# Reordering the prologue that transposes and projects the first four gathered edge groups, with four transpose banks and an earlier start for the first group's edge matmuls

A Trainium2 kernel in raw Bass, reviewed for correctness before it was run.

## The reference

~~~python
import numpy as np
import jax
import jax.numpy as jnp
def _softmax(x, axis=-1):
    return jax.nn.softmax(x, axis=axis)
def _gelu(x):
    return jax.nn.gelu(x, approximate=True)
def _silu(x):
    return jax.nn.silu(x)
def _sigmoid(x):
    return jax.nn.sigmoid(x)
def _layernorm(x, axis=-1, eps=1e-05):
    m = jnp.mean(x, axis=axis, keepdims=True)
    v = jnp.var(x, axis=axis, keepdims=True)
    return (x - m) / jnp.sqrt(v + eps)
def _scatter_add(tgt, idx, src, axis=0):
    return tgt.at[idx].add(src)
def _segment_sum(src, seg, n):
    return jax.ops.segment_sum(src, seg, n)
kernel_name = 'mk_gnn_resnorm_d1_gnn_r8_0db782'
def setup_inputs(seed: int=0):
    np.random.seed(seed)
    _w = jnp.asarray
    def _rec_inputs():
        import jax
        import jax.numpy as jnp
        _gk = jax.random.key(seed)
        x = -0.0001006 + 1 * jax.random.normal(jax.random.fold_in(_gk, 1), (6250, 96), jnp.float32)
        src = jax.random.randint(jax.random.fold_in(_gk, 2), (100000,), 0, 6250, jnp.int32)
        dst = jax.random.randint(jax.random.fold_in(_gk, 3), (100000,), 0, 6250, jnp.int32)
        _o = jnp.argsort(dst, stable=True)
        src = src[_o]
        dst = dst[_o]
        edge_attr_96 = 5.93493e-05 + 1.00006 * jax.random.normal(jax.random.fold_in(_gk, 11), (100000, 96), jnp.float32)
        return (x, src, dst, edge_attr_96)
    x, src, dst, edge_attr_96 = _rec_inputs()
    def _L0_gnn_setup():
        import jax, jax.numpy as jnp
        import numpy as np
        N_NODES = 6250
        N_EDGES = 100000
        IN_DIM = 96
        NUM_HEADS = 8
        HEAD_DIM = IN_DIM // NUM_HEADS
        key = jax.random.key(seed)
        ks = jax.random.split(key, 11)
        s = 1.0 / np.sqrt(IN_DIM)
        return {'x': jax.random.normal(ks[0], (N_NODES, IN_DIM), dtype=jnp.float32), 'edge_index': jax.random.randint(ks[1], (2, N_EDGES), 0, N_NODES, dtype=jnp.int64), 'edge_attr': jax.random.normal(ks[2], (N_EDGES, IN_DIM), dtype=jnp.float32), 'Wq': jax.random.normal(ks[3], (IN_DIM, IN_DIM), dtype=jnp.float32) * s, 'bq': jax.random.normal(ks[4], (IN_DIM,), dtype=jnp.float32) * s, 'Wk': jax.random.normal(ks[5], (IN_DIM, IN_DIM), dtype=jnp.float32) * s, 'bk': jax.random.normal(ks[6], (IN_DIM,), dtype=jnp.float32) * s, 'We': jax.random.normal(ks[7], (IN_DIM, IN_DIM), dtype=jnp.float32) * s, 'be': jax.random.normal(ks[8], (IN_DIM,), dtype=jnp.float32) * s, 'Wv': jax.random.normal(ks[9], (IN_DIM, IN_DIM), dtype=jnp.float32) * s, 'bv': jax.random.normal(ks[10], (IN_DIM,), dtype=jnp.float32) * s}
    _L0_gnn_all = _L0_gnn_setup()
    _L0_gnn_in = {k: v for k, v in _L0_gnn_all.items() if k in ('Wq', 'bq', 'Wk', 'bk', 'We', 'be', 'Wv', 'bv')}
    del _L0_gnn_all
    return {'x': x, 'src': src, 'dst': dst, 'edge_attr_96': edge_attr_96, 'L0_gnn_Wq': _L0_gnn_in['Wq'], 'L0_gnn_bq': _L0_gnn_in['bq'], 'L0_gnn_Wk': _L0_gnn_in['Wk'], 'L0_gnn_bk': _L0_gnn_in['bk'], 'L0_gnn_We': _L0_gnn_in['We'], 'L0_gnn_be': _L0_gnn_in['be'], 'L0_gnn_Wv': _L0_gnn_in['Wv'], 'L0_gnn_bv': _L0_gnn_in['bv']}
def reference(x, src, dst, edge_attr_96, L0_gnn_Wq, L0_gnn_bq, L0_gnn_Wk, L0_gnn_bk, L0_gnn_We, L0_gnn_be, L0_gnn_Wv, L0_gnn_bv):
    import jax
    import jax.numpy as jnp
    def _L0_gnn_ref(x, edge_index, edge_attr, Wq, bq, Wk, bk, We, be, Wv, bv):
        import jax, jax.numpy as jnp
        import numpy as np
        N_NODES = 6250
        N_EDGES = 100000
        IN_DIM = 96
        NUM_HEADS = 8
        HEAD_DIM = IN_DIM // NUM_HEADS
        N = x.shape[0]
        H, D = (NUM_HEADS, HEAD_DIM)
        Q_h = (x @ Wq + bq).reshape(N, H, D)
        K_h = (x @ Wk + bk).reshape(N, H, D)
        V_h = (x @ Wv + bv).reshape(N, H, D)
        E = (edge_attr @ We + be).reshape(-1, H, D)
        src_idx = edge_index[0]
        dst_idx = edge_index[1]
        src = K_h[src_idx]
        dest = Q_h[dst_idx]
        score = src * dest / jnp.sqrt(jnp.asarray(D, x.dtype))
        score = score * E
        score = jnp.exp(jnp.clip(score.sum(-1, keepdims=True), -5.0, 5.0))
        msg = V_h[src_idx] * score
        wV = jax.ops.segment_sum(msg, dst_idx, num_segments=N)
        Z = jax.ops.segment_sum(score, dst_idx, num_segments=N)
        h_out = wV / (Z + 1e-06)
        return h_out.reshape(N, H * D)
    edge_index = jnp.stack([src, dst])
    x = _layernorm(x + _L0_gnn_ref(x, edge_index, edge_attr_96, L0_gnn_Wq, L0_gnn_bq, L0_gnn_Wk, L0_gnn_bk, L0_gnn_We, L0_gnn_be, L0_gnn_Wv, L0_gnn_bv), axis=-1)
    return x
_drawn_inputs = setup_inputs
def setup_inputs(seed=0):
    import zlib
    import numpy as np
    out = dict(_drawn_inputs(seed))
    spreads = {}
    factors = {}
    for name, (base, spread) in spreads.items():
        noise = np.random.default_rng([zlib.crc32(name.encode()), seed]).standard_normal(out[name].shape)
        drawn = base * np.exp(spread * noise) if base else spread * noise
        out[name] = jnp.asarray(drawn.astype(out[name].dtype))
    for name, factor in factors.items():
        out[name] = (out[name] * factor).astype(out[name].dtype)
    return out
~~~

## The kernel before

This version passed the check below.

Parts that the change does not touch are left out, as marked.

~~~python
import concourse.bass as bass
from concourse import mybir
from contextlib import ExitStack
P = 128
N = 6250
E = 100000
D = 96
H = 8
HD = D // H
DA = D + 1
T = 8
GE = T * P
NG = -(-E // GE)
LAST_TILES = -(-E // P) - (NG - 1) * T
NW = -(-N // P)
NR = (NW + 1) * P
ML = D + H
EPS_Z = 1e-6
EPS_LN = 1e-5
U = 8
TURNS = (NG - U) // U
XG = 4
KV_CHUNKS = (4, 6, 10, 10, 8, 6, 4, 2)
Q_CHUNKS = (10, 10, 10, 10, 5, 5)
OT = NW
QB = 5
ZT = 10
MEAN_STEPS, OUT_STEPS = 5, 6
# ... lines 29 to 32 left out
def gnn_program(nc, xT, ones, xrows, src, dst_group, dst_tile, eaT, w_node, w_edge, out):
    f32, bf16, i32 = mybir.dt.float32, mybir.dt.bfloat16, mybir.dt.int32
    ALU, ACT, AX = mybir.AluOpType, mybir.ActivationFunctionType, mybir.AxisListType
    kv_table = nc.dram_tensor("kv_table", (NR, 2 * D), f32, kind="Internal").ap()
    q_table = nc.dram_tensor("q_table", (NR, 3 * D), bf16, kind="Internal").ap()
    rel_table = nc.dram_tensor("rel_table", (NG, GE), bf16, kind="Internal").ap()
    range_table = nc.dram_tensor("range_table", (NG, 2), f32, kind="Internal").ap()
    acc_table = nc.dram_tensor("acc_table", (NR, ML), f32, kind="Internal").ap()
    ctx = ExitStack()
    with ctx:
        def sb(name, shape, dt):
            return ctx.enter_context(nc.sbuf_tensor(name, shape, dt))
        def ps(name, shape, dt):
            return ctx.enter_context(nc.psum_tensor(name, shape, dt))
        sems = []
        def sem(name):
            sems.append(ctx.enter_context(nc.semaphore(name)))
            return sems[-1]
        wn = sb("wn", [DA, 3 * D], f32)
        we = sb("we", [DA, D], f32)
        xt = sb("xt", [P, NR], f32)
        kv = sb("kv", [P, U, T, 2 * D], f32)
        kv_stage = kv[:].rearrange("p s t f -> p (s t) f")[:, 0:NR // P]
        q_parts = sb("q_parts", [P, NR // P, 3, D], bf16)
        q_rest = sb("q_rest", [P, 2, QB, D], f32)
        zeros = sb("zeros", [P, ZT * ML], f32)
        xg = sb("xg", [P, XG, T, D], f32)
        identity = sb("identity", [P, P], f32)
        dstg = sb("dstg", [NG, GE], i32)
        dstp = sb("dstp", [P, NG * T], i32)
        dst_masked = sb("dst_masked", [NG, GE], f32)
        ranges = sb("ranges", [NG, 4], f32)
        ranges_all = sb("ranges_all", [P, NG, 2], f32)
        steps = sb("steps", [P, NG + 1], f32)
        checks = sb("checks", [P, 8], f32)
        base_all = sb("base_all", [P, NG], f32)
        base_int = sb("base_int", [P, NG], i32)
        left_int = sb("left_int", [P, 1], i32)
        window = sb("window", [P, 1], f32)
        rel_group = sb("rel_group", [NG, GE], bf16)
        rel_tile = sb("rel_tile", [P, NG * T], bf16)
        node_id = sb("node_id", [P, 1], f32)
        node_row = sb("node_row", [P, P], f32)
        idx = sb("idx", [P, U, T], i32)
        ea = sb("ea", [DA, 2, GE], f32)
        rel = sb("rel", [P, 4, GE], bf16)
        qwin = sb("qwin", [P, 2, 3, D], bf16)
        xwin = sb("xwin", [P, 4, D], f32)
        pick = sb("pick", [P, 2, GE], bf16)
        place = sb("place", [P, 2, T, P], f32)
        qk = sb("qk", [P, T, D], f32)
        qke = sb("qke", [P, T, D], f32)
        logit = sb("logit", [P, T * H], f32)
        clipped = sb("clipped", [P, 2, T * H], f32)
        msg = sb("msg", [P, 2, T, ML], f32)
        accw = sb("accw", [P, 2, ML], f32)
        rz = sb("rz", [P, 2, H], f32)
        hw = sb("hw", [P, D], f32)
        yw = sb("yw", [P, 2, D], f32)
        outw = sb("outw", [P, 2, D], f32)
        bn = sb("bn", [P, 6], f32)
        stat = sb("stat", [P, 8], f32)
        psE = ps("psE", [P, 2, 512], f32)
        psQ = ps("psQ", [P, 2, 512], f32)
        psA = ps("psA", [P, 2, 512], f32)
        psI = ps("psI", [P, 512], f32)
        psW = ps("psW", [P, 512], f32)
        ps_ids = psI[:, 0:P]
        ps_wt = psW[:, 0:T * H]
        kv_banks = [psE[:, 0], psE[:, 1], psA[:, 0], psA[:, 1]]
        turn_banks, conv_banks = [psE[:, 1], psA[:, 1]], [psA[:, 0], psW[:, :]]
        q_banks = [psQ[:, 0], psQ[:, 1], psW[:, :], psE[:, 0]]
        w_in, we_in, dst_in, ones_in = sem("w_in"), sem("we_in"), sem("dst_in"), sem("ones_in")
        xt_in = [sem(f"xt_in{c}") for c in range(len(KV_CHUNKS))]
        ids_made, ids_up, zero_set = sem("ids_made"), sem("ids_up"), sem("zero_set")
        kv_mm, kv_up, kv_out = sem("kv_mm"), sem("kv_up"), sem("kv_out")
        q_mm, q_hi, q_r, q_mid, q_up = sem("q_mm"), sem("q_hi"), sem("q_r"), sem("q_mid"), sem("q_up")
        q_out = sem("q_out")
        acc_zeroed = sem("acc_zeroed")
        range_up, range_out, range_in = sem("range_up"), sem("range_out"), sem("range_in")
        tables_chain, tables_up, rel_out = sem("tables_chain"), sem("tables_up"), sem("rel_out")
        idx_in = [sem(f"idx_in{i}") for i in range(U)]
        xg_in = [sem(f"xg_in{i}") for i in range(XG)]
        turned, turned_up, conv_mm, conv_up = sem("turned"), sem("turned_up"), sem("conv_mm"), sem("conv_up")
        kv_in = [sem(f"kv_in{i}") for i in range(U)]
        ea_in = [sem(f"ea_in{i}") for i in range(2)]
        rel_in = [sem(f"rel_in{i}") for i in range(4)]
        qwin_in = [sem(f"qwin_in{i}") for i in range(2)]
        xwin_in = [sem(f"xwin_in{i}") for i in range(4)]
        accw_in = [sem(f"accw_in{i}") for i in range(2)]
        accw_out = [sem(f"accw_out{i}") for i in range(2)]
        out_out = [sem(f"out_out{i}") for i in range(2)]
        e_done, q_done, sum_done = sem("e_done"), sem("q_done"), sem("sum_done")
        pick_done, place_done, qk_done, qke_done = sem("pick_done"), sem("place_done"), sem("qk_done"), sem("qke_done")
        logit_done, clip_done, msg_done, merge_done = sem("logit_done"), sem("clip_done"), sem("msg_done"), sem("merge_done")
        exp_done, wt_done = sem("exp_done"), sem("wt_done")
        mean_steps, out_steps, log_done, root_done, fin_done = sem("mean_steps"), sem("out_steps"), sem("log_done"), sem("root_done"), sem("fin_done")
        gathers_begun, outs_begun = sem("gathers_begun"), sem("outs_begun")
        def engine_turns(eng, body):
            for k in range(U):
                body(0, k, k)
            with eng.Fori(1, TURNS) as r:
                for k in range(U):
                    body(r, k, U + k)
            for at in range(TURNS * U, NG + 2):
                body(at // U, at % U, at)
        def edge_pass(first):
            def load_rel(eng, r, k):
                eng.dma_start(rel[:, k % 4], rel_table[bass.ds(U * r + k, 1), :].broadcast_to([P, GE])
                              ).then_inc(rel_in[k % 4], 16)
            def load_idx(eng, g):
                eng.dma_start(idx[:, g], src[g]).then_inc(idx_in[g], 16)
            def load_ea(eng, r, k):
                eng.dma_start(ea[0:D, k % 2], eaT[bass.ds(U * r + k, 1)].rearrange("o d e -> (o d) e")
                              ).then_inc(ea_in[k % 2], 16)
            def load_windows(eng, r, k):
                base = eng.value_load(base_int[0:1, bass.ds(U * r + k, 1)], min_val=0, max_val=NR - P)
                eng.dma_start(qwin[:, k % 2].rearrange("p s d -> p (s d)"), q_table[bass.ds(base, P), :]
                              ).then_inc(qwin_in[k % 2], 16)
                if first:
                    eng.dma_start(xwin[:, k % 4], xrows[bass.ds(base, P), :]).then_inc(xwin_in[k % 4], 16)
            with nc.Block() as block:
                @block.sync
                def _(sp):
                    if first:
                        sp.dma_start(wn[:], w_node).then_inc(w_in, 16)
                        for c, (tile, size) in enumerate(chunked(KV_CHUNKS)):
                            cols = slice(tile * P, (tile + size) * P)
                            sp.dma_start(xt[0:D, cols], xT[:, cols]).then_inc(xt_in[c], 16)
                            if c == 0:
                                sp.dma_start(xt[D:DA, :], ones).then_inc(ones_in, 16)
                            if c == 1:
                                sp.dma_start(dstg[:], dst_group).then_inc(dst_in, 16)
                                sp.dma_start(dstp[:], dst_tile).then_inc(dst_in, 16)
                        sp.dma_start(we[:], w_edge).then_inc(we_in, 16)
                        for s in range(2):
                            sp.dma_start(ea[D:DA, s], ones[:, 0:GE]).then_inc(we_in, 16)
                        for c, (tile, size) in enumerate(chunked(KV_CHUNKS)):
                            sp.wait_ge(kv_up, (tile + size) // 2)
                            sp.dma_start(kv_table[tile * P:(tile + size) * P, :].rearrange("(p t) f -> p t f", p=P),
                                         kv_stage[:, tile:tile + size]).then_inc(kv_out, 16)
# ... lines 174 to 186 left out
                    for g in range(2):
                        load_ea(sp, 0, g)
                    if first:
                        for tile, size in chunked(Q_CHUNKS):
                            sp.wait_ge(q_up, (tile + size) // QB)
# ... lines 192 to 195 left out
                    for g in range(2):
                        load_windows(sp, 0, g)
                    if first:
                        sp.wait_ge(zero_set, 1)
                        sp.dma_start(acc_table.rearrange("(p u t) f -> p u (t f)", p=P, t=ZT),
# ... lines 201 to 205 left out
                    def sums(r, k, at):
# ... lines 207 to 212 left out
                        if at + 1 < NG:
                            base = base_of(g + 1)
                            sp.wait_ge(accw_out[s], 16 * lap(r, k, 2))
                            sp.dma_start(accw[:, 1 - s], acc_table[bass.ds(base, P), :]
                                         ).then_inc(accw_in[1 - s], 16)
                        if first and at >= 2:
                            base = base_of(g - 2)
                            if at >= 3:
# ... lines 221 to 226 left out
                    for s in range(2):
                        sp.wait_ge(accw_out[s], 16 * ((NG - s + 1) // 2))
                        if first:
                            sp.wait_ge(out_out[s], 16 * ((NG - s + 1) // 2))
                @block.gpsimd
                def _(pool):
                    if first:
                        nc.gpsimd.iota(node_id[:], pattern=[[0, 1]], base=0, channel_multiplier=1,
                                       allow_small_or_imprecise_dtypes=True).then_inc(ids_made, 1)
                        nc.gpsimd.iota(node_row[:], pattern=[[1, P]], base=0, channel_multiplier=0,
                                       allow_small_or_imprecise_dtypes=True).then_inc(ids_made, 1)
                    def gathers(r, k, at):
                        if at >= NG:
                            return
                        g = U * r + k
                        if at >= U:
                            pool.wait_ge(msg_done, g - U + 1)
                        if first and at == XG:
                            pool.wait_ge(kv_out, 16 * len(KV_CHUNKS))
                        pool.wait_ge(idx_in[k], 16 * (r + 1))
                        pool.sem_inc(gathers_begun, 1)
                        for t in range(T if at < NG - 1 else LAST_TILES):
                            sources = bass.IndirectOffsetOnAxis(ap=idx[:, k, t:t + 1], axis=0)
                            if first and at < XG:
                                pool.indirect_dma_start(xg[:, k, t], None, xrows, sources).then_inc(xg_in[k], 16)
                            else:
                                pool.indirect_dma_start(kv[:, k, t], None, kv_table, sources
                                                        ).then_inc(kv_in[k], 16)
                    engine_turns(pool, gathers)
                    for s in range(U):
                        groups = len(range(s, NG, U)) - (1 if first and s < XG else 0)
                        missing = (T - LAST_TILES) if s == (NG - 1) % U else 0
                        pool.wait_ge(kv_in[s], 16 * (T * groups - missing))
                    if first:
                        for s in range(XG):
                            pool.wait_ge(xg_in[s], 16 * T)
                    nc.gpsimd.dma_reset()
                @block.tensor
                def _(pe):
                    if first:
                        pe.wait_ge(w_in, 16)
                        pe.wait_ge(ones_in, 16)
                        for c, (tile, size) in enumerate(chunked(KV_CHUNKS)):
                            pe.wait_ge(xt_in[c], 16)
                            nodes = xt[0:DA, tile * P:(tile + size) * P].rearrange("d (p t) -> d t p", t=size)
                            for t in range(0, size, 2):
                                n = (tile + t) // 2
                                if n >= 4:
                                    pe.wait_ge(kv_up, n - 3)
                                for j in range(2):
                                    last = nc.tensor.matmul(kv_banks[n % 4][:, j * 2 * D:(j + 1) * 2 * D],
                                                            nodes[:, t + j], wn[:, 0:2 * D],
                                                            start=True, stop=True)
                                last.then_inc(kv_mm, 1)
                        pe.wait_ge(kv_up, NR // P // 2)
                        for tile, size in chunked(Q_CHUNKS):
                            nodes = xt[0:DA, tile * P:(tile + size) * P].rearrange("d (p t) -> d t p", t=size)
                            for t in range(0, size, QB):
                                n = (tile + t) // QB
                                if n >= 4:
                                    pe.wait_ge(q_r, n - 3)
                                for j in range(QB):
                                    last = nc.tensor.matmul(q_banks[n % 4][:, j * D:(j + 1) * D],
                                                            nodes[:, t + j], wn[:, 2 * D:3 * D],
                                                            start=True, stop=True)
                                last.then_inc(q_mm, 1)
                        pe.wait_ge(we_in, 48)
                        pe.wait_ge(q_r, NR // P // QB)
                    def to_edges_q(r, k, at):
                        g = U * r + k
                        pe.wait_ge(qwin_in[k % 2], 16 * lap(r, k, 2))
                        pe.wait_ge(pick_done, g + 1)
                        if at >= 1:
                            pe.wait_ge(qk_done, g)
                        for t in range(T):
                            for s in range(3):
                                last = nc.tensor.matmul(
                                    psQ[:, t // 4, (t % 4) * D:(t % 4 + 1) * D],
                                    pick[:, k % 2, t * P:(t + 1) * P], qwin[:, k % 2, s],
                                    start=(s == 0), stop=(s == 2))
                        last.then_inc(q_done, 1)
                    def to_edges_e(r, k, at):
                        g = U * r + k
                        pe.wait_ge(ea_in[k % 2], 16 * lap(r, k, 2))
                        if at >= 1:
                            pe.wait_ge(qke_done, g)
                        for t in range(T):
                            last = nc.tensor.matmul(
                                psE[:, t // 4, (t % 4) * D:(t % 4 + 1) * D],
                                ea[:, k % 2, t * P:(t + 1) * P], we[:], start=True, stop=True)
                        last.then_inc(e_done, 1)
                    def products(r, k, at):
                        g = U * r + k
                        if at + 1 < NG:
                            to_edges_q(r, k + 1, at + 1)
                            to_edges_e(r, k + 1, at + 1)
                        if at < NG:
                            s = k % 2
                            pe.wait_ge(place_done, g + 1)
                            pe.wait_ge(wt_done, g + 1)
                            if at >= 2:
                                pe.wait_ge(merge_done, g - 1)
                            pe.wait_ge(msg_done, g + 1)
                            for t in range(T):
                                last = nc.tensor.matmul(psA[:, s, 0:ML], place[:, s, t], msg[:, s, t],
                                                        start=(t == 0), stop=(t == T - 1))
                            last.then_inc(sum_done, 1)
                    if first:
                        pe.wait_ge(ids_up, 2)
                        turned_x = xt[0:DA, 0:XG * GE].rearrange("d (g t e) -> d g t e", g=XG, t=T)
                        for g in range(XG):
                            pe.wait_ge(xg_in[g], 16 * T)
                            for b in range(2):
                                n = 2 * g + b
                                if n >= 2:
                                    pe.wait_ge(turned_up, n - 1)
                                for t in range(4):
                                    last = nc.tensor.transpose(turn_banks[b][0:D, t * P:(t + 1) * P],
                                                               xg[:, g, 4 * b + t], identity[:])
                                last.then_inc(turned, 1)
                            for b in range(T // 2):
                                n = T // 2 * g + b
                                if n >= 2:
                                    pe.wait_ge(conv_up, n - 1)
                                if b % 2 == 0:
                                    pe.wait_ge(turned_up, 2 * g + b // 2 + 1)
                                for j in range(2):
                                    last = nc.tensor.matmul(conv_banks[n % 2][:, j * 2 * D:(j + 1) * 2 * D],
                                                            turned_x[:, g, 2 * b + j], wn[:, 0:2 * D],
                                                            start=True, stop=True)
                                last.then_inc(conv_mm, 1)
                        pe.wait_ge(conv_up, T // 2 * XG)
                    to_edges_e(0, 0, 0)
                    to_edges_q(0, 0, 0)
                    engine_turns(pe, products)
                @block.scalar
                def _(act):
                    for g in range(XG):
                        load_idx(act, g)
                    if first:
                        nc.scalar.preload_act_table_set("natural_log_exp_and_others")
                        for n in range(NR // P // 2):
                            if 8 <= n < 8 + U - XG:
                                load_idx(act, n - 8 + XG)
                            act.wait_ge(kv_mm, n + 1)
                            nc.scalar.activation(
                                kv_stage[:, 2 * n:2 * n + 2],
                                kv_banks[n % 4][:, 0:4 * D].rearrange("p (j f) -> p j f", j=2), ACT.Copy
                            ).then_inc(kv_up, 1)
                    else:
                        for g in range(XG, U):
                            load_idx(act, g)
                    if first:
                        def leading(n):
                            act.wait_ge(q_mm, n + 1)
                            nc.scalar.activation(
                                q_parts[:, n * QB:(n + 1) * QB, 0],
                                q_banks[n % 4][:, 0:QB * D].rearrange("p (j f) -> p j f", j=QB), ACT.Copy,
                                scale=float(HD) ** -0.5).then_inc(q_hi, 1)
                        leading(0)
                        for n in range(NR // P // QB):
                            if n + 1 < NR // P // QB:
                                leading(n + 1)
                            act.wait_ge(q_r, n + 1)
                            nc.scalar.activation(q_parts[:, n * QB:(n + 1) * QB, 1], q_rest[:, n % 2],
                                                 ACT.Copy).then_inc(q_mid, 1)
                    if first:
                        act.wait_ge(kv_out, 16 * len(KV_CHUNKS))
                        for g in range(XG):
                            for b in range(2):
                                act.wait_ge(turned, 2 * g + b + 1)
                                cols = slice((2 * g + b) * 4 * P, (2 * g + b + 1) * 4 * P)
                                nc.scalar.activation(xt[0:D, cols], turn_banks[b][0:D, :], ACT.Copy
                                                     ).then_inc(turned_up, 1)
                            for b in range(T // 2):
                                n = T // 2 * g + b
                                act.wait_ge(conv_mm, n + 1)
                                nc.scalar.activation(
                                    kv[:, g, 2 * b:2 * b + 2],
                                    conv_banks[n % 2][:, 0:4 * D].rearrange("p (j f) -> p j f", j=2), ACT.Copy
                                ).then_inc(conv_up, 1)
                    def weights(r, k, at):
                        g = U * r + k
                        if first and at >= 2:
                            act.wait_ge(out_steps, OUT_STEPS * (g - 2) + 3)
                            nc.scalar.activation(stat[:, 3:4], stat[:, 2:3], ACT.Ln).then_inc(log_done, 1)
                            act.wait_ge(log_done, g - 1)
                            nc.scalar.activation(stat[:, 4:5], stat[:, 3:4], ACT.Exp, scale=-0.5
                                                 ).then_inc(root_done, 1)
                        if at < NG:
                            act.wait_ge(clip_done, g + 1)
                            if at >= 1:
                                act.wait_ge(msg_done, g)
                            nc.scalar.activation(ps_wt, clipped[:, k % 2], ACT.Exp).then_inc(exp_done, 1)
                            if at >= 2:
                                act.wait_ge(sum_done, g - 1)
                            nc.scalar.activation(msg[:, k % 2, :, D:ML],
                                                 clipped[:, k % 2].rearrange("p (t h) -> p t h", t=T),
                                                 ACT.Exp).then_inc(wt_done, 1)
                        if at + 3 < NG:
                            load_rel(act, r, k + 3)
                        if at + 2 < NG:
                            load_ea(act, r, k + 2)
                            load_windows(act, r, k + 2)
                        if at + U < NG:
                            act.dma_start(idx[:, k], src[bass.ds(g + U, 1)].rearrange("o p t -> (o p) t")
                                          ).then_inc(idx_in[k], 16)
                    engine_turns(act, weights)
                @block.vector
                def _(dve):
                    chained = [0]
                    def link(ins):
                        chained[0] += 1
                        ins.then_inc(tables_chain, 1)
                        dve.wait_ge(tables_chain, chained[0])
                    if first:
                        dve.wait_ge(ids_made, 2)
                        nc.vector.tensor_copy(ps_ids, node_row[:]).then_inc(ids_up, 1)
                        nc.vector.tensor_scalar(identity[:], node_row[:], node_id[:], None, ALU.is_equal
                                                ).then_inc(ids_up, 1)
                        nc.vector.memset(zeros[:], 0.0).then_inc(zero_set, 1)
                        dve.wait_ge(dst_in, 32)
                        nc.vector.tensor_reduce(ranges[:, 0:1], dstg[:], AX.X, ALU.min)
                        link(nc.vector.scalar_tensor_tensor(out=dst_masked[:], in0=dstg[:], scalar=float(N),
                                                            in1=dstg[:], op0=ALU.is_lt, op1=ALU.mult))
                        link(nc.vector.tensor_reduce(ranges[:, 2:3], dst_masked[:], AX.X, ALU.max))
                        nc.vector.tensor_tensor(ranges[:, 1:2], ranges[:, 2:3], ranges[:, 0:1],
                                                ALU.subtract).then_inc(range_up, 1)
                        dve.wait_ge(range_in, 16)
                        link(nc.vector.reduce_max(checks[:, 0:1], ranges_all[:, :, 1], AX.X))
                        link(nc.vector.tensor_scalar(checks[:, 1:2], checks[:, 0:1], float(P), None, ALU.is_lt))
                        nc.vector.tensor_scalar(base_all[:], ranges_all[:, :, 0], checks[:, 1:2], None, ALU.mult)
                        nc.vector.memset(window[:], 0.0)
                        link(nc.vector.tensor_scalar(ranges[:, 3:4], ranges[:, 0:1], checks[0:NG, 1:2], None,
                                                     ALU.mult))
                    else:
                        link(nc.vector.tensor_scalar(window[:], window[:], float(P), None, ALU.add))
                        nc.vector.tensor_scalar(base_all[:], base_all[:], 0.0, window[:], ALU.mult, ALU.add)
                        link(nc.vector.tensor_copy(ranges[:, 3:4], window[0:NG, :]))
                    nc.vector.tensor_copy(base_int[:], base_all[:])
                    nc.vector.tensor_scalar(rel_group[:], dstg[:], ranges[:, 3:4], None, ALU.subtract)
                    link(nc.vector.tensor_tensor(rel_tile[:].rearrange("p (g t) -> p g t", t=T),
                                                 dstp[:].rearrange("p (g t) -> p g t", t=T),
                                                 base_all[:].unsqueeze(2).broadcast_to([P, NG, T]),
                                                 ALU.subtract))
                    dve.sem_inc(tables_up, 1)
                    if first:
                        nc.vector.tensor_copy(steps[:, 0:1], base_all[:, 0:1])
                        nc.vector.tensor_tensor(steps[:, 1:NG], base_all[:, 1:NG], base_all[:, 0:NG - 1],
                                                ALU.subtract)
                        nc.vector.tensor_scalar(checks[:, 2:3], base_all[:, 0:1], 0.0, None, ALU.is_le)
# ... lines 478 to 519 left out
                    def merge(r, k, at):
                        s = k % 2
                        dve.wait_ge(accw_in[s], 16 * lap(r, k, 2))
                        dve.wait_ge(sum_done, U * r + k + 1)
                        nc.vector.tensor_tensor(accw[:, s], psA[:, s, 0:ML], accw[:, s],
                                                ALU.add).then_inc(merge_done, 1)
                    def mean_step(n, r, k, at):
                        if not first or not 0 <= at < NG:
                            return
                        g = U * r + k
# ... lines 530 to 548 left out
                    def out_step(n, r, k, at):
                        if not first or not 0 <= at < NG:
                            return
                        g = U * r + k
# ... lines 553 to 582 left out
                    def arithmetic(r, k, at):
# ... lines 584 to 596 left out
                        if at >= 1:
                            dve.wait_ge(qke_done, g)
                        if first and at < XG:
                            dve.wait_ge(conv_up, T // 2 * (k + 1))
                        else:
                            fills = r if first and k < XG else r + 1
                            dve.wait_ge(kv_in[k], 16 * (T * fills - (T - nt)))
                        nc.vector.tensor_tensor(
                            qk[:].rearrange("p (b t) d -> p b t d", b=2),
                            psQ[:, :, 0:4 * D].rearrange("p b (t d) -> p b t d", t=4),
                            kv[:, k, :, 0:D].rearrange("p (b t) d -> p b t d", b=2),
                            ALU.mult).then_inc(qk_done, 1)
                        out_step(0, *window_before)
# ... lines 610 to 613 left out
                        nc.vector.tensor_tensor(
                            qke[:].rearrange("p (b t) d -> p b t d", b=2),
                            psE[:, :, 0:4 * D].rearrange("p b (t d) -> p b t d", t=4),
                            qk[:].rearrange("p (b t) d -> p b t d", b=2), ALU.mult).then_inc(qke_done, 1)
                        out_step(1, *window_before)
# ... lines 619 to 639 left out
                        nc.vector.tensor_tensor(
                            msg[:, s, :, 0:D].rearrange("p t (h d) -> p t h d", h=H),
                            kv[:, k, :, D:2 * D].rearrange("p t (h d) -> p t h d", h=H),
                            ps_wt.rearrange("p (t h) -> p t h", t=T).unsqueeze(3)
                            .broadcast_to([P, T, H, HD]), ALU.mult).then_inc(msg_done, 1)
# ... lines 645 to 657 left out
        def all_outputs():
            hsum = q_parts[:].rearrange("p t s d -> p (t s d)").bitcast(f32)[:, 0:OT * ML]
            hsum = hsum.rearrange("p (t f) -> p t f", t=OT)
            rows = kv[:].rearrange("p s t f -> p (s t f)")
            xr = rows[:, 0:OT * D].rearrange("p (t f) -> p t f", t=OT)
            y = xt[:, 0:OT * D].rearrange("p (t f) -> p t f", t=OT)
            y2 = rows[:, OT * D:2 * OT * D].rearrange("p (t f) -> p t f", t=OT)
            rzs = rows[:, 2 * OT * D:2 * OT * D + OT * H].rearrange("p (t h) -> p t h", t=OT)
            st = dst_stats
            with nc.Block() as block:
# ... lines 668 to 674 left out
                @block.scalar
                def _(act):
                    act.wait_ge(log_done, 1)
                    nc.scalar.activation(y2, y, ACT.Square).then_inc(root_done, 1)
                    act.wait_ge(log_done, 2)
                    nc.scalar.activation(st[:, 3], st[:, 2], ACT.Sqrt).then_inc(root_done, 1)
                @block.vector
# ... lines 682 to 707 left out
        dst_stats = sb("dst_stats", [P, 5, OT], f32)
        edge_pass(True)
        left = nc.values_load(left_int[0:1, 0:1], min_val=0, max_val=2)
        with nc.If(left > 0):
# ... lines 712 to 717 left out
def kernel(x, src, dst, edge_attr_96, L0_gnn_Wq, L0_gnn_bq, L0_gnn_Wk, L0_gnn_bk, L0_gnn_We, L0_gnn_be,
# ... lines 719 to 728 left out
    xrows[:N] = x
    src_pad = np.zeros(NG * GE, src.dtype)
    src_pad[:E] = src
    dst_pad = np.full(NG * GE, N, dst.dtype)
    dst_pad[:E] = dst
    eaT = np.zeros((NG * GE, D), ea.dtype)
    eaT[:E] = ea
    arrays = {
# ... lines 737 to 739 left out
        "src": np.ascontiguousarray(src_pad.reshape(NG, T, P).transpose(0, 2, 1)),
        "dst_group": dst_pad.reshape(NG, GE),
        "dst_tile": np.ascontiguousarray(dst_pad.reshape(NG * T, P).T),
        "eaT": np.ascontiguousarray(eaT.reshape(NG, GE, D).transpose(0, 2, 1)),
        "w_node": np.concatenate([np.concatenate([wk, wv, wq], 1), np.concatenate([bk, bv, bq])[None]], 0),
        "w_edge": np.concatenate([we, be[None]], 0),
    }
    nc = bacc.Bacc("TRN2", target_bir_lowering=False, num_devices=1)
    args = [nc.dram_tensor(n, a.shape, mybir.dt.from_np(a.dtype), kind="ExternalInput").ap()
            for n, a in arrays.items()]
    out = nc.dram_tensor("out", (NR, D), mybir.dt.float32, kind="ExternalOutput").ap()
# ... lines 751 to 754 left out
~~~

## The change

The first four groups' source rows are gathered raw, transposed on TensorE and projected to K and V on chip, so that they need not wait for the K/V table. The change runs all eight transposes back to back over four PSUM banks. ScalarE copies them to `xt` before it waits for the table's stores. Only groups 0 and 1 are projected before the first group's edge matmuls are issued. Groups 2 and 3 follow, so VectorE can begin group 0 sooner.

~~~diff
--- before.py
+++ after.py
@@ -99,9 +99,9 @@
         psW = ps("psW", [P, 512], f32)
         ps_ids = psI[:, 0:P]
         ps_wt = psW[:, 0:T * H]
         kv_banks = [psE[:, 0], psE[:, 1], psA[:, 0], psA[:, 1]]
-        turn_banks, conv_banks = [psE[:, 1], psA[:, 1]], [psA[:, 0], psW[:, :]]
+        turn_banks, conv_banks = [psE[:, 1], psA[:, 1], psQ[:, 0], psQ[:, 1]], [psA[:, 0], psW[:, :]]
         q_banks = [psQ[:, 0], psQ[:, 1], psW[:, :], psE[:, 0]]
         w_in, we_in, dst_in, ones_in = sem("w_in"), sem("we_in"), sem("dst_in"), sem("ones_in")
         xt_in = [sem(f"xt_in{c}") for c in range(len(KV_CHUNKS))]
         ids_made, ids_up, zero_set = sem("ids_made"), sem("ids_up"), sem("zero_set")
@@ -332,33 +332,38 @@
                                                         start=(t == 0), stop=(t == T - 1))
                             last.then_inc(sum_done, 1)
                     if first:
                         pe.wait_ge(ids_up, 2)
-                        turned_x = xt[0:DA, 0:XG * GE].rearrange("d (g t e) -> d g t e", g=XG, t=T)
-                        for g in range(XG):
-                            pe.wait_ge(xg_in[g], 16 * T)
-                            for b in range(2):
-                                n = 2 * g + b
-                                if n >= 2:
-                                    pe.wait_ge(turned_up, n - 1)
-                                for t in range(4):
-                                    last = nc.tensor.transpose(turn_banks[b][0:D, t * P:(t + 1) * P],
-                                                               xg[:, g, 4 * b + t], identity[:])
-                                last.then_inc(turned, 1)
+                        for n in range(2 * XG):
+                            pe.wait_ge(xg_in[n // 2], 16 * T)
+                            if n >= 4:
+                                pe.wait_ge(turned_up, n - 3)
+                            for t in range(4):
+                                last = nc.tensor.transpose(turn_banks[n % 4][0:D, t * P:(t + 1) * P],
+                                                           xg[:, n // 2, 4 * (n % 2) + t], identity[:])
+                            last.then_inc(turned, 1)
+                        def convert(g):
+                            turned_x = xt[0:DA, g * GE:(g + 1) * GE]
                             for b in range(T // 2):
                                 n = T // 2 * g + b
                                 if n >= 2:
                                     pe.wait_ge(conv_up, n - 1)
                                 if b % 2 == 0:
                                     pe.wait_ge(turned_up, 2 * g + b // 2 + 1)
                                 for j in range(2):
                                     last = nc.tensor.matmul(conv_banks[n % 2][:, j * 2 * D:(j + 1) * 2 * D],
-                                                            turned_x[:, g, 2 * b + j], wn[:, 0:2 * D],
-                                                            start=True, stop=True)
+                                                            turned_x[:, (2 * b + j) * P:(2 * b + j + 1) * P],
+                                                            wn[:, 0:2 * D], start=True, stop=True)
                                 last.then_inc(conv_mm, 1)
-                        pe.wait_ge(conv_up, T // 2 * XG)
+                        for g in range(2):
+                            convert(g)
+                        pe.wait_ge(turned_up, 2 * XG)
                     to_edges_e(0, 0, 0)
                     to_edges_q(0, 0, 0)
+                    if first:
+                        for g in range(2, XG):
+                            convert(g)
+                        pe.wait_ge(conv_up, T // 2 * XG)
                     engine_turns(pe, products)
                 @block.scalar
                 def _(act):
                     for g in range(XG):
@@ -390,22 +395,19 @@
                             act.wait_ge(q_r, n + 1)
                             nc.scalar.activation(q_parts[:, n * QB:(n + 1) * QB, 1], q_rest[:, n % 2],
                                                  ACT.Copy).then_inc(q_mid, 1)
                     if first:
+                        for n in range(2 * XG):
+                            act.wait_ge(turned, n + 1)
+                            nc.scalar.activation(xt[0:D, n * 4 * P:(n + 1) * 4 * P], turn_banks[n % 4][0:D, :],
+                                                 ACT.Copy).then_inc(turned_up, 1)
                         act.wait_ge(kv_out, 16 * len(KV_CHUNKS))
-                        for g in range(XG):
-                            for b in range(2):
-                                act.wait_ge(turned, 2 * g + b + 1)
-                                cols = slice((2 * g + b) * 4 * P, (2 * g + b + 1) * 4 * P)
-                                nc.scalar.activation(xt[0:D, cols], turn_banks[b][0:D, :], ACT.Copy
-                                                     ).then_inc(turned_up, 1)
-                            for b in range(T // 2):
-                                n = T // 2 * g + b
-                                act.wait_ge(conv_mm, n + 1)
-                                nc.scalar.activation(
-                                    kv[:, g, 2 * b:2 * b + 2],
-                                    conv_banks[n % 2][:, 0:4 * D].rearrange("p (j f) -> p j f", j=2), ACT.Copy
-                                ).then_inc(conv_up, 1)
+                        for n in range(T // 2 * XG):
+                            act.wait_ge(conv_mm, n + 1)
+                            nc.scalar.activation(
+                                kv[:, 2 * n // T, 2 * n % T:2 * n % T + 2],
+                                conv_banks[n % 2][:, 0:4 * D].rearrange("p (j f) -> p j f", j=2), ACT.Copy
+                            ).then_inc(conv_up, 1)
                     def weights(r, k, at):
                         g = U * r + k
                         if first and at >= 2:
                             act.wait_ge(out_steps, OUT_STEPS * (g - 2) + 3)
~~~

## The check

The check is the build for the chip, then a run in the instruction-level simulator with its race detector on. The run must end, and the outputs must be finite and agree with the reference within bounds. The ways it can end:

A. it passes
B. a data race: two accesses to the same memory (SBUF, PSUM or DRAM) that nothing orders, a PSUM bank conflict among them
C. a semaphore race: a wait that different increments can meet, or an increment or clear that is not ordered with a wait and can change what the wait sees
D. deadlock or hang: instructions wait on each other for ever, whether the build finds the cycle, the simulator stops, or the run times out
E. NaN or inf turns up in an output or on the way
F. wrong values: finite, but they differ from the reference by more than the check allows
G. a read of memory that was never written or still holds another tile's data, or an access out of bounds
H. the build refuses the kernel: no space, an operand or instruction that the hardware rules do not allow, or a check of the builder such as low-precision accumulation
I. the chip stops the program with an error

## The review, before the run

**Transpose banks.** The new banks `psQ[:, 0], psQ[:, 1]` were last used as `q_banks` for projection batches 8 and 9. PE has passed `pe.wait_ge(q_r, NR // P // QB)`, which is 10, before any transpose. The projection loop already relies on `q_r` to free these banks. `psE[:, 1]` and `psA[:, 1]` were K/V banks, and `pe.wait_ge(kv_up, NR // P // 2)` (25) frees them.

Within the loop, n=4 waits for `turned_up` 1 and n=7 for 4. Each is exactly the copy that empties bank n%4. Four 128-column outputs fill the 512 columns that ScalarE reads on partitions 0 to 95, so no unwritten PSUM is read.

**Handing the banks on.** `to_edges_e(0, 0, 0)` writes both psE banks and `to_edges_q(0, 0, 0)` both psQ banks. The new `pe.wait_ge(turned_up, 2 * XG)` waits for all eight copies first. The two converts' own `turned_up` waits reach only 4. Each psQ accumulation starts with `s == 0` and completes before the next column block begins, so earlier written-bits do no harm.

**xt.** ScalarE now overwrites `xt[0:D, ...]` before the `kv_out` wait. The stores counted by `kv_out` read `kv_stage`, which lies in `kv`, not in `xt`. The earlier readers of `xt` are projection matmuls. They precede the transposes on PE and are also covered by `kv_up` 25 and `q_r` 10, so `turned` orders the overwrite. Row D keeps its ones. The `kv_out` wait still stands before the first write to `kv`.

**Convert.** n = 4g+b. Banks `psA[:, 0]` and `psW` alternate, and `conv_up >= n - 1` frees the bank of n-2. For b=0 and b=2 the `turned_up` waits are 2g+1 and 2g+2, the two halves of the group. The slice `(2 * b + j) * P` inside `g * GE` selects the same columns as the old rearrange.

On ScalarE, `2 * n // T` and `2 * n % T` parse as (2n)//8 and (2n)%8. With 2n = 8g+2b they give g and 2b. For n=15 that is slot 3, tiles 6 and 7. Sixteen `conv_mm` meet sixteen `conv_up`.

**New overlap.** Group 0 can be in VectorE while groups 2 and 3 are converted. VectorE waits `conv_up, T // 2 * (k + 1)`. ScalarE copies in order of n, so 4 means that slot 0 is complete. VectorE reads psQ, psE and `kv[:, 0]` while PE and ScalarE use psA0, psW and `kv[:, 2:4]`. Neither banks nor bytes overlap.

`ps_wt` in psW is first written by `weights`, after all sixteen copies in ScalarE order, and the last copy waited for the last matmul. `products` first writes `psA[:, 0]` after `pe.wait_ge(conv_up, T // 2 * XG)`. `psA[:, 1]` was freed by `turned_up` 8.

**Deadlock.** The four raw gathers wait only for `idx_in`; Pool's `kv_out` wait comes at `at == XG`. ScalarE copies all eight transposes before it needs any `conv_mm`, which matches PE's order. After convert(1), PE waits for `ea_in`, `qwin_in` and `pick_done` 1. The first loads of `ea` and the windows are on SP, not behind ScalarE's conversions. `pick_done` 1 comes from VectorE, whose visible conversion wait for group 0 is 4, reached after convert(0). VectorE's later need for `exp_done` waits on ScalarE, which waits on converts 2 and 3, and those have no wait of their own on VectorE. No cycle is visible.

**Semaphores.** `turned`, `turned_up`, `conv_mm` and `conv_up` each have one incrementing engine. `xg_in[g]` is awaited at its full 8·16 = 128, and waiting on it twice is harmless. The second pass skips all the new code through `if first`.

**Numerics.** Operands, fp32 copies and matmul shapes are unchanged.

**Least trusted place.** This is `to_edges_q(0, 0, 0)` ahead of converts 2 and 3. It would hang if the elided VectorE code needed `conv_up` above 8 before pick 0, or if the first `rel` load hung on ScalarE's `weights`. The ring pattern of `load_rel(act, r, k + 3)` implies that the first three loads are made elsewhere, before the loop.

A 0.93, B 0.025, C 0.005, D 0.02, E 0.003, F 0.007, G 0.004, H 0.005, I 0.001

Forecast: A

## The result

The version failed with a data race.

~~~text
RaceCondition: Single-core race (core 0)
WRITE(psW) without proper synchronization with prior op READ(psW) which is Activation instruction #77, but this WRITE is only synchronized with Activation instructions through #75.
Prior Instruction I-3915 : ACT Activation wait:S[conv_mm]>=16 out=[dt.float32@kv_set+5760:[[12288, 128], [1, 384]]] in=[dt.float32@psW_set:[[512, 128], [1, 384]], 0, 1, 0] func=ActivationFunctionType.Copy  update:S[conv_up]++1
Current Instruction I-3917 : ACT Activation wait:S[clip_done]>=1 out=[dt.float32@psW_set:[[512, 128], [1, 64]]] in=[dt.float32@clipped_set:[[128, 128], [1, 64]], 0, 1, 0] func=ActivationFunctionType.Exp  update:S[exp_done]++1
~~~

## The repair

A later version passed the same check. Against the failing version:

~~~diff
--- before.py
+++ after.py
@@ -401,18 +401,19 @@
                             nc.scalar.activation(xt[0:D, n * 4 * P:(n + 1) * 4 * P], turn_banks[n % 4][0:D, :],
                                                  ACT.Copy).then_inc(turned_up, 1)
                         act.wait_ge(kv_out, 16 * len(KV_CHUNKS))
                         for n in range(T // 2 * XG):
                             act.wait_ge(conv_mm, n + 1)
                             nc.scalar.activation(
                                 kv[:, 2 * n // T, 2 * n % T:2 * n % T + 2],
                                 conv_banks[n % 2][:, 0:4 * D].rearrange("p (j f) -> p j f", j=2), ACT.Copy
                             ).then_inc(conv_up, 1)
+                        act.wait_ge(conv_up, T // 2 * XG)
                     def weights(r, k, at):
                         g = U * r + k
                         if first and at >= 2:
                             act.wait_ge(out_steps, OUT_STEPS * (g - 2) + 3)
                             nc.scalar.activation(stat[:, 3:4], stat[:, 2:3], ACT.Ln).then_inc(log_done, 1)
                             act.wait_ge(log_done, g - 1)
                             nc.scalar.activation(stat[:, 4:5], stat[:, 3:4], ACT.Exp, scale=-0.5
                                                  ).then_inc(root_done, 1)
                         if at < NG:
~~~

## Why

**The two instructions.** The bank `psW` has two uses that meet here. It is `conv_banks[1]`, which ScalarE reads in every odd conversion copy. Its first 64 columns are also `ps_wt`, which ScalarE writes in `weights` with `nc.scalar.activation(ps_wt, clipped[:, k % 2], ACT.Exp)`.

The prior instruction is copy n=15. It waits for `conv_mm` 16, and its output offset 5760 is 3·8·192 + 6·192, which is `kv` slot 3, tile 6. The current instruction waits `clip_done` 1 and increments `exp_done`, so it is the first Exp, for group 0. It overwrites columns 0 to 63, and the copy reads columns 0 to 383. Both instructions are on ScalarE, and the checker does not accept their program order as proof that the read has finished.

**Why the version before passed.** PE ran `pe.wait_ge(conv_up, T // 2 * XG)`, that is 16, before `to_edges_e(0, 0, 0)` and `to_edges_q(0, 0, 0)`. VectorE needs the results of those matmuls to produce group 0's logits and `clip_done` 1. So `clip_done` 1 carried the completion of all sixteen copies back to ScalarE. No line on ScalarE stated this order; it was a side effect of where PE waited.

**What the change removed.** Group 0's matmuls now come after only `convert(0)`, `convert(1)` and `pe.wait_ge(turned_up, 2 * XG)`. The last `conv_up` wait in those converts is at n=7, for 6. VectorE's own wait for group 0, `dve.wait_ge(conv_up, T // 2 * (k + 1))`, asks for 4. The wait for 16 moved behind `to_edges_q(0, 0, 0)`, so `clip_done` 1 no longer says anything about copy 15.

**The number in the message.** The strongest remaining proof is ScalarE's own wait for `conv_mm` 16. The matmuls of n=15 ran after `pe.wait_ge(conv_up, n - 1)`, that is 14, so copies 0 to 13 had completed. Copy 15 is #77, copy 14 is #76 and copy 13 is #75, counting one number per copy. This matches "only synchronized with Activation instructions through #75". Copy 14 reads `psA[:, 0]`, so copy 15 is the only unordered reader of `psW`.

**The repair.** It adds one line after the conversion loop: `act.wait_ge(conv_up, T // 2 * XG)`. Only the copies increment `conv_up`, and sixteen increments make the value 16. The wait is therefore met only when copy 15 has completed, and the Exp follows it on the same engine. This is real ordering of the two accesses and does not merely hide the report.

It adds no cycle. The sixteen copies stand before it on ScalarE, and PE's `convert(2)` and `convert(3)` wait only for `conv_up`, `turned_up` and their place behind the first `to_edges` calls.

**What could stay.** The repaired version keeps the four transpose banks, the flattened transpose loop, the earlier copies into `xt`, the moved `kv_out` wait, the new `kv` indices and the early `to_edges` calls, and it passes.

**What is not settled.** VectorE's waits between the group 0 matmuls and `clip_done` are in elided lines, so that part of the old chain is inferred from the data flow and from the earlier pass. Moving `convert(2)`, `convert(3)` and PE's wait for 16 back before `to_edges_e` should also restore the order, at the price of the earlier start; this is not run. Moving the wait alone would hang, because copies 8 to 15 need the matmuls of `convert(2)` and `convert(3)`.

## On a chip

Nothing shown settles whether a chip would go wrong. The Trainium skill's page "ScalarE: Activation LUTs" says that back-to-back ACTIVATEs overlap by about 93 ns, but no page measures a write that follows a read of the same PSUM on that engine, and the queue is in order. If the Exp's write did overtake the read, the code shows that the first 64 of the K columns of `kv` slot 3, tile 6 could receive weights in place of keys.

## The review in hindsight

The step that went wrong is "`ps_wt` in psW is first written by `weights`, after all sixteen copies in ScalarE order, and the last copy waited for the last matmul." It took the program order of one engine as completion order. The matmul half of the sentence is right, but the hazard was the copy's own read.

The code showed waits between instructions of one engine that share bytes. In `weights`, ScalarE runs `act.wait_ge(log_done, g - 1)` between its own Ln and its own Exp, and VectorE's `link` waits after its own instructions. VectorE's `dve.wait_ge(qke_done, g)` is the same kind of case as the fault: it stands between its own read of `qk` and its next write of `qk`.

The counts were already in the review: it had `conv_up >= n - 1` and VectorE's 4. Asking which `conv_up` value `clip_done` 1 implies, before and after the change, gives 16 and then, by the lines shown, a guarantee of only 6. With the `conv_mm` wait the best is 14, which leaves copies 14 and 15 uncovered, and copy 15 reads `psW`.

The review named `to_edges_q(0, 0, 0)` ahead of converts 2 and 3 as the least trusted place. That is the right spot, but there it weighed only a hang, and nowhere did it work out the ordering that the moved wait had supplied through `clip_done`.

## What to carry to other kernels

When a wait moves later on one engine, list every access that was ordered through it, including accesses on the engine that makes the increment. Where two ScalarE or two VectorE instructions touch the same bytes and one of them writes, look for a wait or an explicit drain between them, a barrier that drains the engine, or a chain through another engine; program order on ScalarE did not satisfy this race detector, and the Trainium skill's page "VectorE: DVE Perf Modes" records stale same-engine reads after writes without a semaphore. For a PSUM bank with two uses, work out the semaphore value that the new writer's waits imply and compare it with the count of the last reader.
